# Reordering of the per-unit finish on the vector engine and of the edge-score matmuls on the tensor engine in the two-head attention layer

A Trainium2 kernel in raw Bass, reviewed for correctness before it was run.

## The reference

~~~python
import numpy as np
import jax
import jax.numpy as jnp
def _softmax(x, axis=-1):
    return jax.nn.softmax(x, axis=axis)
def _gelu(x):
    return jax.nn.gelu(x, approximate=True)
def _silu(x):
    return jax.nn.silu(x)
def _sigmoid(x):
    return jax.nn.sigmoid(x)
def _layernorm(x, axis=-1, eps=1e-05):
    m = jnp.mean(x, axis=axis, keepdims=True)
    v = jnp.var(x, axis=axis, keepdims=True)
    return (x - m) / jnp.sqrt(v + eps)
def _scatter_add(tgt, idx, src, axis=0):
    return tgt.at[idx].add(src)
def _segment_sum(src, seg, n):
    return jax.ops.segment_sum(src, seg, n)
kernel_name = 'mk_gnn_preln_d2_gnn_r8_af65fc'
def setup_inputs(seed: int=0):
    np.random.seed(seed)
    _w = jnp.asarray
    def _rec_inputs():
        import jax
        import jax.numpy as jnp
        _gk = jax.random.key(seed)
        x = -0.000202 + 1 * jax.random.normal(jax.random.fold_in(_gk, 1), (12500, 64), jnp.float32)
        _s = jax.random.randint(jax.random.fold_in(_gk, 2), (100000,), 0, 12500, jnp.int32)
        _d = jax.random.randint(jax.random.fold_in(_gk, 3), (100000,), 0, 12500, jnp.int32)
        _loop = jnp.arange(12500, dtype=jnp.int32)
        src = jnp.concatenate([_s, _d, _loop])
        dst = jnp.concatenate([_d, _s, _loop])
        _o = jnp.argsort(dst, stable=True)
        src = src[_o]
        dst = dst[_o]
        edge_attr_64 = -8.16379e-05 + 0.999858 * jax.random.normal(jax.random.fold_in(_gk, 12), (212500, 64), jnp.float32)
        return (x, src, dst, edge_attr_64)
    x, src, dst, edge_attr_64 = _rec_inputs()
    def _L0_gnn_setup():
        import jax, jax.numpy as jnp
        import numpy as np
        N_NODES = 12500
        N_EDGES = 200000
        IN_SIZE = 64
        OUT_SIZE = 64
        N_HEADS = 2
        NEG_SLOPE = 0.2
        BN_EPS = 1e-05
        key = jax.random.key(seed)
        ks = jax.random.split(key, 8)
        atom = jax.random.normal(ks[0], (N_NODES, IN_SIZE), dtype=jnp.float32)
        bond = jax.random.normal(ks[1], (N_EDGES, IN_SIZE), dtype=jnp.float32)
        W = jax.random.normal(ks[2], (IN_SIZE, OUT_SIZE * N_HEADS), dtype=jnp.float32) * 0.1
        attn_l = jax.random.normal(ks[3], (N_HEADS, OUT_SIZE), dtype=jnp.float32) * 0.1
        attn_r = jax.random.normal(ks[4], (N_HEADS, OUT_SIZE), dtype=jnp.float32) * 0.1
        bn_gamma = jnp.ones((OUT_SIZE,), dtype=jnp.float32)
        bn_beta = jnp.zeros((OUT_SIZE,), dtype=jnp.float32)
        src = jax.random.randint(ks[5], (N_EDGES,), 0, N_NODES, dtype=jnp.int32)
        dst = jax.random.randint(ks[6], (N_EDGES,), 0, N_NODES, dtype=jnp.int32)
        return {'atom': atom, 'bond': bond, 'W': W, 'attn_l': attn_l, 'attn_r': attn_r, 'bn_gamma': bn_gamma, 'bn_beta': bn_beta, 'src': src, 'dst': dst}
    _L0_gnn_all = _L0_gnn_setup()
    _L0_gnn_in = {k: v for k, v in _L0_gnn_all.items() if k in ('W', 'attn_l', 'attn_r', 'bn_gamma', 'bn_beta')}
    del _L0_gnn_all
    def _L1_gnn_setup():
        import jax, jax.numpy as jnp
        import numpy as np
        N_NODES = 6250
        N_EDGES = 100000
        D = 64
        NEG_SLOPE = 0.2
        def _gat_conv(x, src, dst, W, a_src, a_dst, b, n_nodes):
            h = x @ W
            alpha_s = h @ a_src
            alpha_d = h @ a_dst
            e = alpha_s[src] + alpha_d[dst]
            e = jnp.where(e > 0, e, NEG_SLOPE * e)
            m = jax.ops.segment_max(e, dst, num_segments=n_nodes)
            m = jnp.where(jnp.isfinite(m), m, 0.0)
            ex = jnp.exp(e - m[dst])
            s = jax.ops.segment_sum(ex, dst, num_segments=n_nodes)
            alpha = ex / (s[dst] + 1e-16)
            out = jax.ops.segment_sum(alpha[:, None] * h[src], dst, num_segments=n_nodes)
            return out + b
        def _add_self_loops(edge_index, n_nodes):
            loop = jnp.arange(n_nodes, dtype=edge_index.dtype)
            src = jnp.concatenate([edge_index[0], loop])
            dst = jnp.concatenate([edge_index[1], loop])
            return (src, dst)
        key = jax.random.key(seed)
        ks = jax.random.split(key, 16)
        x = jax.random.normal(ks[0], (N_NODES, D), dtype=jnp.float32)
        edge_index = jax.random.randint(ks[1], (2, N_EDGES), 0, N_NODES, dtype=jnp.int32)
        sc = 1.0 / np.sqrt(D)
        def lin(k):
            return jax.random.uniform(k, (D, D), jnp.float32, -sc, sc)
        def att(k):
            return jax.random.uniform(k, (D,), jnp.float32, -sc, sc)
        return {'x': x, 'edge_index': edge_index, 'W1': lin(ks[2]), 'a1s': att(ks[3]), 'a1d': att(ks[4]), 'b1': jnp.zeros((D,), jnp.float32), 'W2': lin(ks[5]), 'a2s': att(ks[6]), 'a2d': att(ks[7]), 'b2': jnp.zeros((D,), jnp.float32), 'W3': lin(ks[8]), 'a3s': att(ks[9]), 'a3d': att(ks[10]), 'b3': jnp.zeros((D,), jnp.float32)}
    _L1_gnn_all = _L1_gnn_setup()
    _L1_gnn_in = {k: v for k, v in _L1_gnn_all.items() if k in ('W1', 'a1s', 'a1d', 'b1', 'W2', 'a2s', 'a2d', 'b2', 'W3', 'a3s', 'a3d', 'b3')}
    del _L1_gnn_all
    return {'x': x, 'src': src, 'dst': dst, 'edge_attr_64': edge_attr_64, 'L0_gnn_W': _L0_gnn_in['W'], 'L0_gnn_attn_l': _L0_gnn_in['attn_l'], 'L0_gnn_attn_r': _L0_gnn_in['attn_r'], 'L0_gnn_bn_gamma': _L0_gnn_in['bn_gamma'], 'L0_gnn_bn_beta': _L0_gnn_in['bn_beta'], 'L1_gnn_W1': _L1_gnn_in['W1'], 'L1_gnn_a1s': _L1_gnn_in['a1s'], 'L1_gnn_a1d': _L1_gnn_in['a1d'], 'L1_gnn_b1': _L1_gnn_in['b1'], 'L1_gnn_W2': _L1_gnn_in['W2'], 'L1_gnn_a2s': _L1_gnn_in['a2s'], 'L1_gnn_a2d': _L1_gnn_in['a2d'], 'L1_gnn_b2': _L1_gnn_in['b2'], 'L1_gnn_W3': _L1_gnn_in['W3'], 'L1_gnn_a3s': _L1_gnn_in['a3s'], 'L1_gnn_a3d': _L1_gnn_in['a3d'], 'L1_gnn_b3': _L1_gnn_in['b3']}
def reference(x, src, dst, edge_attr_64, L0_gnn_W, L0_gnn_attn_l, L0_gnn_attn_r, L0_gnn_bn_gamma, L0_gnn_bn_beta, L1_gnn_W1, L1_gnn_a1s, L1_gnn_a1d, L1_gnn_b1, L1_gnn_W2, L1_gnn_a2s, L1_gnn_a2d, L1_gnn_b2, L1_gnn_W3, L1_gnn_a3s, L1_gnn_a3d, L1_gnn_b3):
    import jax
    import jax.numpy as jnp
    def _L0_gnn_ref(atom, bond, W, attn_l, attn_r, bn_gamma, bn_beta, src, dst):
        import jax, jax.numpy as jnp
        import numpy as np
        N_NODES = 12500
        N_EDGES = 200000
        IN_SIZE = 64
        OUT_SIZE = 64
        N_HEADS = 2
        NEG_SLOPE = 0.2
        BN_EPS = 1e-05
        N = atom.shape[0]
        H, D = attn_l.shape
        h_edge = ((atom[src] + bond) @ W).reshape(-1, H, D)
        h_node = (atom @ W).reshape(-1, H, D)
        el = jnp.einsum('ehd,hd->eh', h_edge, attn_l)
        er = jnp.einsum('nhd,hd->nh', h_node, attn_r)
        s = el + er[dst]
        s = jnp.where(s > 0, s, NEG_SLOPE * s)
        smax = jax.ops.segment_max(s, dst, num_segments=N)
        ex = jnp.exp(s - smax[dst])
        denom = jax.ops.segment_sum(ex, dst, num_segments=N)
        alpha = ex / denom[dst]
        ft = jax.ops.segment_sum(h_edge * alpha[..., None], dst, num_segments=N)
        h = ft.mean(axis=1)
        mu = h.mean(axis=0)
        var = h.var(axis=0)
        h = (h - mu) / jnp.sqrt(var + BN_EPS) * bn_gamma + bn_beta
        h = jax.nn.relu(h)
        return h
    def _L1_gnn_ref(x, edge_index, W1, a1s, a1d, b1, W2, a2s, a2d, b2, W3, a3s, a3d, b3):
        import jax, jax.numpy as jnp
        import numpy as np
        N_NODES = 6250
        N_EDGES = 100000
        D = 64
        NEG_SLOPE = 0.2
        def _gat_conv(x, src, dst, W, a_src, a_dst, b, n_nodes):
            h = x @ W
            alpha_s = h @ a_src
            alpha_d = h @ a_dst
            e = alpha_s[src] + alpha_d[dst]
            e = jnp.where(e > 0, e, NEG_SLOPE * e)
            m = jax.ops.segment_max(e, dst, num_segments=n_nodes)
            m = jnp.where(jnp.isfinite(m), m, 0.0)
            ex = jnp.exp(e - m[dst])
            s = jax.ops.segment_sum(ex, dst, num_segments=n_nodes)
            alpha = ex / (s[dst] + 1e-16)
            out = jax.ops.segment_sum(alpha[:, None] * h[src], dst, num_segments=n_nodes)
            return out + b
        def _add_self_loops(edge_index, n_nodes):
            loop = jnp.arange(n_nodes, dtype=edge_index.dtype)
            src = jnp.concatenate([edge_index[0], loop])
            dst = jnp.concatenate([edge_index[1], loop])
            return (src, dst)
        n = x.shape[0]
        src, dst = _add_self_loops(edge_index, n)
        h = _gat_conv(x, src, dst, W1, a1s, a1d, b1, n)
        h = jax.nn.relu(h)
        h = _gat_conv(h, src, dst, W2, a2s, a2d, b2, n)
        h = jax.nn.relu(h)
        return _gat_conv(h, src, dst, W3, a3s, a3d, b3, n)
    edge_index = jnp.stack([src, dst])
    h = jnp.maximum(_layernorm(x, axis=-1), 0.0)
    x = x + _L0_gnn_ref(h, edge_attr_64, L0_gnn_W, L0_gnn_attn_l, L0_gnn_attn_r, L0_gnn_bn_gamma, L0_gnn_bn_beta, src, dst)
    h = jnp.maximum(_layernorm(x, axis=-1), 0.0)
    x = x + _L1_gnn_ref(h, edge_index, L1_gnn_W1, L1_gnn_a1s, L1_gnn_a1d, L1_gnn_b1, L1_gnn_W2, L1_gnn_a2s, L1_gnn_a2d, L1_gnn_b2, L1_gnn_W3, L1_gnn_a3s, L1_gnn_a3d, L1_gnn_b3)
    return x
_drawn_inputs = setup_inputs
def setup_inputs(seed=0):
    import zlib
    import numpy as np
    out = dict(_drawn_inputs(seed))
    spreads = {'L0_gnn_bn_gamma': (1.0, 0.2),
     'L0_gnn_bn_beta': (0.0, 0.1),
     'L1_gnn_b1': (0.0, 0.8),
     'L1_gnn_b2': (0.0, 0.281),
     'L1_gnn_b3': (0.0, 0.1)}
    factors = {'L1_gnn_a1s': 8.0,
     'L1_gnn_a1d': 64.0,
     'L1_gnn_W2': 3.038,
     'L1_gnn_a2s': 63.779,
     'L1_gnn_a2d': 59.845,
     'L1_gnn_a3s': 64.0,
     'L1_gnn_a3d': 64.0}
    for name, (base, spread) in spreads.items():
        noise = np.random.default_rng([zlib.crc32(name.encode()), seed]).standard_normal(out[name].shape)
        drawn = base * np.exp(spread * noise) if base else spread * noise
        out[name] = jnp.asarray(drawn.astype(out[name].dtype))
    for name, factor in factors.items():
        out[name] = (out[name] * factor).astype(out[name].dtype)
    return out
~~~

## The kernel before

This version passed the check below.

Parts that the change does not touch are left out, as marked.

~~~python
from contextlib import ExitStack
import concourse.bass as bass
from concourse import mybir
F32 = mybir.dt.float32
I32 = mybir.dt.int32
BF16 = mybir.dt.bfloat16
ALU = mybir.AluOpType
ACT = mybir.ActivationFunctionType
AX = mybir.AxisListType
P = 128
D = 64
NB = 125
Q = 18
CAP = P * Q
GROUP = 4
BANK = 512
CHUNKS = -(-Q // GROUP)
SLOPE = 0.2
EPS = 1e-5
BIG = float(2 ** 80)
ROW = D + 2
def bcast(ap, axis, count):
# ... lines 23 to 28 left out
class Constants:
    def __init__(self, nc, ctx):
        def sb(name, shape, dt=F32):
            return ctx.enter_context(nc.sbuf_tensor(name, shape, dt))
# ... lines 33 to 39 left out
    def sem(self, name):
        self.taken.append(self.nc.alloc_semaphore(name=name))
# ... lines 42 to 58 left out
def list_units(nc, con, dst, unit_ints, unit_floats, n_nodes, n_edges):
# ... lines 60 to 65 left out
    with ExitStack() as ctx:
        def sb(name, shape, dt=F32):
            return ctx.enter_context(nc.sbuf_tensor(name, shape, dt))
        def ps(name):
            return ctx.enter_context(nc.psum_tensor(name, [P, BANK], F32))
# ... lines 71 to 113 left out
        MADE = 13
# ... lines 115 to 273 left out
def first_nodes(nc, con, x, attn_l, attn_r, w, table, heads, n_nodes):
    nb = n_nodes // NB
    with ExitStack() as ctx:
        def sb(name, shape, dt=F32):
            return ctx.enter_context(nc.sbuf_tensor(name, shape, dt))
        def ps(name):
            return ctx.enter_context(nc.psum_tensor(name, [P, BANK], F32))
# ... lines 281 to 336 left out
def middle_nodes(nc, con, x, h0, gamma, beta, w, a_src, a_dst, x_mid, table, n_nodes):
    nb = n_nodes // NB
    with ExitStack() as ctx:
        def sb(name, shape, dt=F32):
            return ctx.enter_context(nc.sbuf_tensor(name, shape, dt))
        def ps(name):
            return ctx.enter_context(nc.psum_tensor(name, [P, BANK], F32))
# ... lines 344 to 413 left out
def attention_layer(nc, con, name, units, src, dst, table, out, edge_attr=None, attn_l=None, w_out=None,
                    bias=None, residual=None, next_weights=None):
    unit_ints, unit_floats = units
    first = edge_attr is not None
    heads = 2 if first else 1
    row = D + 2 * heads
    part = D + 1
    vals = 2 * heads
    out_cols = D if (first or residual is not None) else ROW
    OUT_LAG = 3 if residual is None else 2
    PARTS = 3
    SCORE_AT = BANK // 2
    PROJ_AT = P
    MAX_AT = BANK // 2
    with ExitStack() as ctx:
        def sb(tag, shape, dt=F32):
            return ctx.enter_context(nc.sbuf_tensor(f"{name}_{tag}", shape, dt))
        def ps(tag):
            return ctx.enter_context(nc.psum_tensor(f"{name}_{tag}", [P, BANK], F32))
# ... lines 433 to 465 left out
        result_t = sb("result_t", [heads * D, NB])
        if first:
            edges = two(sb, "edges", [P, Q, D])
            pairs_t = sb("pairs_t", [P, Q // 2, P])
# ... lines 470 to 500 left out
        split_made, expanded, logits_made, weights_made = (
            sem("split_made"), sem("expanded"), sem("logits_made"), sem("weights_made"))
        rows_weighted, aggregated = sem("rows_weighted"), sem("aggregated")
        result_made, result_turned, result_copied, projected, out_made = (
            sem("result_made"), sem("result_turned"), sem("result_copied"), sem("projected"), sem("out_made"))
        def last_pair(eng):
            last = eng.value_load(con.last_unit[0:1, 0:1], min_val=0, max_val=unit_ints.shape[0] - 3)
            return eng.snap(last // 2)
        def unit_pairs(eng):
            return eng.snap(last_pair(eng) + 1)
        with nc.Block() as block:
            @block.sync
            def _(sp):
                last = last_pair(sp)
                pairs = sp.snap(last + 1)
                def node0_of(ints):
                    return sp.value_load(ints[0:1, 0:1], min_val=0, max_val=table.shape[0] - NB)
                def window(array, edge0):
                    return array[bass.ds(edge0, CAP)].rearrange("(p t) -> p t", p=P)
                def wait_used(sem, value, wait):
                    if wait:
                        wait_apart(sp, sem, value, passed_sp)
                def load_unit(u, h, k, wait):
                    sp.dma_start(unit_int[h][:, :], unit_ints[bass.ds(u, 1), :]).then_inc(int_loaded[h], 16)
                    wait_apart(sp, int_loaded[h], 16 * k + 16, passed_sp)
                    node0 = node0_of(unit_int[h])
                    edge0 = sp.value_load(unit_int[h][0:1, 1:2], min_val=0, max_val=src.shape[0] - CAP)
                    wait_used(gathered[h], 16 * Q * k, wait)
                    sp.dma_start(idx[h][:, :], window(src, edge0)).then_inc(idx_loaded[h], 16)
                    wait_used(onehot_built, 2 * k + h - 1, wait)
                    sp.dma_start(dst_ids[h][:, :], window(dst, edge0)).then_inc(meta_loaded[h], 16)
                    wait_used(rows_weighted, 2 * k + h - 1, wait)
                    sp.dma_start(unit_par[h][:, :], unit_floats[bass.ds(u, 1), :].to_broadcast([P, 4])
                                 ).then_inc(meta_loaded[h], 16)
                    if first:
                        sp.dma_start(edges[h][:, :, :], edge_attr[bass.ds(edge0, CAP), :]
                                     .rearrange("(p t) d -> p t d", p=P)).then_inc(edges_loaded[h], 16)
                    sp.dma_start(own[h][:, :], table[bass.ds(node0, NB), :]).then_inc(own_loaded[h], 16)
                def load_residual(n, h):
                    if residual is not None:
                        node0 = node0_of(unit_int[h])
                        if not (isinstance(n, int) and n == 0):
                            wait_apart(sp, out_made, n, passed_sp)
                        sp.dma_start(res_sb[h][:, :], residual[bass.ds(node0, NB), :]
                                     ).then_inc(res_loaded[h], 16)
                def store(u, h, k):
                    sp.dma_start(store_int[:, :], unit_ints[bass.ds(u, 1), :]).then_inc(store_int_loaded, 16)
                    wait_apart(sp, store_int_loaded, 16 * u + 16, passed_sp)
                    node0 = node0_of(store_int)
                    wait_apart(sp, stored[1 - h], 16 * k + 32 + 16 * h, passed_sp)
                    wait_apart(sp, out_made, u + OUT_LAG, passed_sp)
                    sp.dma_start(out[bass.ds(node0, NB), :], out_sb[h][:, :]).then_inc(stored[h], 16)
                if first:
                    for half in range(2):
                        sp.dma_start(w_cols[half * D:(half + 1) * D, :], w_out).then_inc(w_loaded, 16)
                        sp.dma_start(w_heads[half * D:(half + 1) * D, :], w_out[:, half * D:(half + 1) * D]
                                     ).then_inc(w_loaded, 16)
                    sp.dma_start(al[:, :], attn_l.rearrange("h d -> (h d)").partition_broadcast(P)
                                 ).then_inc(w_loaded, 16)
                else:
                    sp.dma_start(bias_sb[:, :], bias.partition_broadcast(NB)).then_inc(w_loaded, 16)
                    if next_weights:
                        load_extended(sp, ext, *next_weights, w_loaded)
                for h in range(2):
                    sp.sem_inc(stored[h], 32)
                sp.sem_inc(res_loaded[1], 16)
                load_unit(0, 0, 0, False)
                load_unit(1, 1, 0, False)
                for h in range(2):
                    load_residual(h, h)
                    load_unit(2 + h, h, 1, True)
                with sp.Fori(0, last) as i:
                    for h in range(2):
                        n = sp.snap(2 * i + 2 + h)
                        load_residual(n, h)
                        load_unit(n + 2, h, i + 2, True)
                        store(sp.snap(2 * i + h), h, i)
                for h in range(2):
                    store(sp.snap(2 * last + h), h, last)
                for h in range(2):
                    wait_apart(sp, idx_loaded[h], 16 * pairs + 16, passed_sp)
                    wait_apart(sp, meta_loaded[h], 32 * pairs + 32, passed_sp)
                    wait_apart(sp, own_loaded[h], 16 * pairs + 16, passed_sp)
                    if first:
                        wait_apart(sp, edges_loaded[h], 16 * pairs + 16, passed_sp)
                    wait_apart(sp, stored[h], 16 * pairs + 32, passed_sp)
            @block.gpsimd
            def _(gp):
                pairs = unit_pairs(gp)
                with gp.Fori(0, pairs) as i:
                    for h in range(2):
                        gp.wait_ge(rows_taken[h], i + 1)
                        wait_apart(gp, idx_loaded[h], 16 * i + 16, passed_gp)
                        for t in range(Q):
                            gp.indirect_dma_start(rows_in[h][:, t, :], None, table[:, :],
                                                  bass.IndirectOffsetOnAxis(ap=idx[h][:, t:t + 1], axis=0)
                                                  ).then_inc(gathered[h], 16)
            @block.vector
            def _(ve):
                pairs = unit_pairs(ve)
                STEPS = 20 if first else 23
                ve.wait_ge(w_loaded, 5 * 16 if first else 4 * 16 if next_weights else 16)
                if first:
                    step = own_steps(ve, w_made)
                    step(ve.tensor_tensor(al[:, :], al[:, :], w_cols[:, :], ALU.mult))
                    step(ve.tensor_reduce(wl[:, :], al[:, :].rearrange("p (h d) -> p h d", h=heads), AX.X,
                                          ALU.add))
                    step(ve.memset(pair_w[:, :], 0.0))
                    step(ve.tensor_copy(pair_w[0:D, 0:heads], wl[0:D, :]))
                    step(ve.tensor_copy(pair_w[D:P, heads:2 * heads], wl[D:P, :]))
                elif next_weights:
                    make_extended(ve, own_steps(ve, w_made), ext)
                step = own_steps(ve, state_set)
                step(ve.memset(acc[:, :], 0.0))
                step(ve.memset(rescale[1][:, :], 0.0))
                step(ve.memset(max_state[:, :], 0.0))
                step(ve.memset(ps_acc[0:NB, 0:heads * part], 0.0))
                if residual is not None:
                    step(ve.memset(res_sb[1][:, :], 0.0))
                step(ve.memset(ps_out[:, :], 0.0))
                ve.sem_inc(result_turned, 1)
                def build_onehot(n, k, h):
                    ve.wait_ge(meta_loaded[h], 32 * k + 32)
                    ve.tensor_scalar(dst_local[:, :], dst_ids[h][:, :], unit_par[h][:, 0:1], None,
                                     ALU.subtract).then_inc(local_made, 1)
                    ve.wait_ge(local_made, n + 1)
                    ve.tensor_tensor(onehot[h][:, :, :], bcast(con.iota_nodes[:, :], 1, Q),
                                     bcast(dst_local[:, :], 2, NB), ALU.is_equal).then_inc(onehot_built, 1)
                def finish(i, h, n, step):
                    ve.wait_ge(weights_made, 2 * n + 2)
                    for hd in range(heads):
                        span = slice(hd * part, (hd + 1) * part)
                        step(ve.scalar_tensor_tensor(acc[:, span], acc[:, span], rescale[1 - h][:, hd:hd + 1],
                                                     ps_acc[0:NB, span], ALU.mult, ALU.add))
                    step(ve.tensor_scalar(inverse[:, :], acc[:, D::part], 1e-16, None, ALU.add))
                    step(ve.reciprocal(inverse[:, :], inverse[:, :]))
                    if first:
                        step(ve.tensor_scalar(result[:, 0:D], acc[:, 0:D], inverse[:, 0:1], None, ALU.mult))
                        ve.tensor_scalar(result[:, D:2 * D], acc[:, part:part + D], inverse[:, 1:2], None,
                                         ALU.mult).then_inc(result_made, 1)
                        return
                    ve.scalar_tensor_tensor(result[:, :], acc[:, 0:D], inverse[:, 0:1], bias_sb[:, :],
                                            ALU.mult, ALU.add).then_inc(result_made, 1)
                    if residual is not None:
                        ve.wait_ge(result_made, n + 1)
                        ve.wait_ge(res_loaded[1 - h], 16 * i + 16)
                        ve.wait_ge(stored[1 - h], 16 * i + 16 + 16 * h)
                        ve.tensor_tensor(out_sb[1 - h][:, :], result[:, :], res_sb[1 - h][:, :], ALU.add
                                         ).then_inc(out_made, 1)
                def begin(h, step):
                    carries, begins, low = (unit_par[h][0:NB, k:k + 1] for k in (1, 2, 3))
                    step(ve.tensor_copy(node_vals[:, 0:heads], own[h][:, D + heads:row]))
                    if first:
                        step(ve.tensor_scalar(max_before[:, :], max_state[:, :], carries, low, ALU.mult, ALU.add))
                        return
                    step(ve.tensor_tensor(self_max[:, :], own[h][:, D:D + 1], own[h][:, D + 1:D + 2], ALU.add))
                    step(ve.scalar_tensor_tensor(self_max[:, :], self_max[:, :], SLOPE, self_max[:, :],
                                                 ALU.mult, ALU.max))
                    step(ve.tensor_scalar(self_max[:, :], self_max[:, :], begins, None, ALU.mult))
                    step(ve.scalar_tensor_tensor(max_before[:, :], max_state[:, :], carries, self_max[:, :],
                                                 ALU.mult, ALU.add))
                def begin_sums(h, step):
                    carries, begins = (unit_par[h][0:NB, k:k + 1] for k in (1, 2))
                    ve.tensor_scalar(self_row[:, 0:D], own[h][:, 0:D], begins, None, ALU.mult)
                    step(ve.tensor_copy(self_row[:, D:part], begins))
                    step(ve.scalar_tensor_tensor(acc[:, :], acc[:, :], carries, self_row[:, :],
                                                 ALU.mult, ALU.add))
                def weigh(i, h, n, k_next, step):
                    ve.wait_ge(gathered[h], 16 * Q * i + 16 * Q)
                    ve.wait_ge(own_loaded[h], 16 * i + 16)
                    if first:
                        ve.wait_ge(scores_copied, n + 1)
                        ve.wait_ge(edges_loaded[h], 16 * i + 16)
                        ve.tensor_tensor(scores_sum[:, :, :], edge_scores[:, :, :], rows_in[h][:, :, D:D + heads],
                                         ALU.add).then_inc(scores_ready, 1)
                        ve.tensor_tensor(edges[h][:, :, :], edges[h][:, :, :], rows_in[h][:, :, 0:D], ALU.add
                                         ).then_inc(rows_taken[h], 1)
                    begin(h, step)
                    ve.wait_ge(aggregated, n + 1)
                    build_onehot(n + 1, k_next, 1 - h)
                    finish(i, h, n, step)
                    if not first:
                        begin_sums(h, step)
                    for hd in range(heads):
                        ve.wait_ge(masked_made, heads * n + hd + 1)
                        ve.tensor_reduce(column_max[:, hd, :], masked[:, hd, :, :].rearrange("p t n -> p n t"),
                                         AX.X, ALU.max).then_inc(columns_maxed, 1)
                    ve.wait_ge(maxima_turned, n + 1)
                    step(ve.tensor_reduce(max_src[:, :], ps_acc[0:NB, MAX_AT:MAX_AT + heads * P]
                                          .rearrange("p (h e) -> p h e", h=heads), AX.X, ALU.max))
                    step(ve.tensor_tensor(max_unit[:, :], node_vals[:, 0:heads], max_src[:, :], ALU.add))
                    step(ve.scalar_tensor_tensor(max_unit[:, :], max_unit[:, :], SLOPE, max_unit[:, :],
                                                 ALU.mult, ALU.max))
                    step(ve.tensor_tensor(node_vals[:, heads:vals], max_before[:, :], max_unit[:, :], ALU.max))
                    step(ve.tensor_copy(node_split[:, 0, :], node_vals[:, :]))
                    step(ve.tensor_tensor(rest[:, :], node_vals[:, :], node_split[:, 0, :], ALU.subtract))
                    step(ve.tensor_copy(node_split[:, 1, :], rest[:, :]))
                    ve.tensor_tensor(node_split[:, 2, :], rest[:, :], node_split[:, 1, :], ALU.subtract
                                     ).then_inc(split_made, 1)
                    step(ve.tensor_tensor(rescale[h][:, :], max_before[:, :], node_vals[:, heads:vals],
                                          ALU.subtract))
                    step(ve.tensor_copy(max_state[:, :], node_vals[:, heads:vals]))
                    ve.wait_ge(expanded, n + 1)
                    step(ve.tensor_reduce(edge_vals[:, :, :], ps_edge[:, 0:Q * PARTS * vals]
                                          .rearrange("p (t s k) -> p t k s", s=PARTS, k=vals), AX.X, ALU.add))
                    scores = scores_sum[:, :, :] if first else rows_in[h][:, :, D:D + 1]
                    step(ve.tensor_tensor(logits[:, :, :], scores, edge_vals[:, :, 0:heads], ALU.add))
                    step(ve.scalar_tensor_tensor(logits[:, :, :], logits[:, :, :], SLOPE, logits[:, :, :],
                                                 ALU.mult, ALU.max))
                    step(ve.tensor_tensor(logits[:, :, :], logits[:, :, :], edge_vals[:, :, heads:vals],
                                          ALU.subtract))
                    ve.tensor_scalar(logits[:, :, :], logits[:, :, :], 0.0, None, ALU.min).then_inc(logits_made, 1)
                    ve.wait_ge(weights_made, 2 * n + 3)
                    rows = edges[h] if first else rows_in[h]
                    for hd in range(heads):
                        ins = ve.tensor_tensor(weighted[:, :, hd * part:hd * part + D], rows[:, :, 0:D],
                                               bcast(weights[:, :, hd], 2, D), ALU.mult)
                    if not first:
                        ins.then_inc(rows_taken[h], 1)
                    ve.tensor_copy(weighted[:, :, D::part], weights[:, :, :]).then_inc(rows_weighted, 1)
                for h in range(2):
                    ve.sem_inc(rows_taken[h], 1)
                build_onehot(0, 0, 0)
                with ve.Fori(0, pairs) as i:
                    for h in range(2):
                        n = ve.snap(2 * i + h)
                        step = own_steps(ve, chain, ve.snap(n * STEPS))
                        weigh(i, h, n, i + h, step)
                        assert step.taken() == STEPS, step.taken()
                n = ve.snap(2 * pairs)
                ve.wait_ge(aggregated, n + 1)
                finish(pairs, 0, n, own_steps(ve, chain, ve.snap(n * STEPS)))
            @block.scalar
            def _(ac):
                pairs = unit_pairs(ac)
                def copy_pairs(n):
                    ac.wait_ge(pairs_turned, n + 1)
                    for j0 in range(0, Q // 2, GROUP):
                        j1 = min(j0 + GROUP, Q // 2)
                        ins = ac.activation(
                            pairs_t[:, j0:j1, :],
                            ps_big[j0 // GROUP][:, 0:(j1 - j0) * P].rearrange("p (j e) -> p j e", e=P),
                            ACT.Copy)
                    ins.then_inc(pairs_copied, 1)
                def copy_scores(n):
                    ac.wait_ge(scored, n + 1)
                    ac.activation(edge_scores[:, :, :], ps_out[:, SCORE_AT:SCORE_AT + Q * heads]
                                  .rearrange("p (t k) -> p t k", k=heads), ACT.Copy
                                  ).then_inc(scores_copied, 1)
                def make_mask(n, h):
                    ac.wait_ge(onehot_built, n + 1)
                    ac.activation(mask[:, :, :], onehot[h][:, :, :], ACT.Copy, bias=-BIG, scale=BIG
                                  ).then_inc(mask_made, 1)
                def copy_result(n):
                    if residual is None:
                        ac.wait_ge(result_turned, n + 1)
                        ac.activation(result_t[:, :], ps_out[0:heads * D, 0:NB], ACT.Copy if first else ACT.Relu
                                      ).then_inc(result_copied, 1)
                def copy_out(i, h, n):
                    if residual is None:
                        ac.wait_ge(projected, n + 1)
                        ac.wait_ge(stored[h], 16 * i + 16)
                        ac.activation(out_sb[h][:, :], ps_out[0:NB, PROJ_AT:PROJ_AT + out_cols], ACT.Copy,
                                      scale=1.0 / heads).then_inc(out_made, 1)
                ac.sem_inc(weights_made, 1)
                ac.wait_ge(state_set, 2)
                ac.activation(rescale[1][:, :], rescale[1][:, :], ACT.Exp).then_inc(weights_made, 1)
                if first:
                    copy_pairs(0)
                    copy_scores(0)
                make_mask(0, 0)
                with ac.Fori(0, pairs) as i:
                    for h in range(2):
                        n = ac.snap(2 * i + h)
                        ac.wait_ge(mask_made, n + 1)
                        if first:
                            ac.wait_ge(scores_ready, n + 1)
                        else:
                            ac.wait_ge(gathered[h], 16 * Q * i + 16 * Q)
                        for hd in range(heads):
                            for t in range(Q):
                                score = scores_sum[:, t, hd:hd + 1] if first else rows_in[h][:, t, D:D + 1]
                                ins = ac.activation(masked[:, hd, t, :], mask[:, t, :], ACT.Identity, bias=score)
                            ins.then_inc(masked_made, 1)
                        ac.wait_ge(turned, n + 1)
                        for g in range(CHUNKS):
                            cols = len(chunk_cols(g)) * P
                            ins = ac.activation(onehot_t[:, g * BANK:g * BANK + cols], ps_big[g][0:NB, 0:cols],
                                                ACT.Copy)
                        ins.then_inc(onehot_copied, 1)
                        copy_result(n)
                        if first:
                            copy_pairs(n + 1)
                        if not first:
                            ac.wait_ge(masked_made, n + 1)
                            make_mask(n + 1, 1 - h)
                        ac.wait_ge(logits_made, n + 1)
                        ac.activation(weights[:, :, :], logits[:, :, :], ACT.Exp).then_inc(weights_made, 1)
                        ac.activation(rescale[h][:, :], rescale[h][:, :], ACT.Exp).then_inc(weights_made, 1)
                        copy_out(i, h, n)
                        if first:
                            copy_scores(n + 1)
                            make_mask(n + 1, 1 - h)
                for h in range(2):
                    n = ac.snap(2 * pairs + h)
                    copy_result(n)
                    copy_out(pairs, h, n)
            @block.tensor
            def _(te):
                pairs = unit_pairs(te)
                def turn_pairs(n, k, h):
                    te.wait_ge(edges_loaded[h], 16 * k + 16)
                    for j in range(Q // 2):
                        ins = te.transpose(ps_big[j // GROUP][:, j % GROUP * P:(j % GROUP + 1) * P],
                                           edges[h][:, 2 * j:2 * j + 2, :].rearrange("p t d -> p (t d)"),
                                           con.ident[:, :])
                    ins.then_inc(pairs_turned, 1)
                def score_pairs(n):
                    te.wait_ge(pairs_copied, n + 1)
                    for j in range(Q // 2):
                        at = SCORE_AT + 2 * heads * j
                        ins = te.matmul(ps_out[:, at:at + 2 * heads], pairs_t[:, j, :], pair_w[:, :])
                    ins.then_inc(scored, 1)
                def turn_onehot(n, h):
                    te.wait_ge(onehot_built, n + 1)
                    for t in range(Q):
                        ins = te.transpose(ps_big[t // GROUP][0:NB, t % GROUP * P:(t % GROUP + 1) * P],
                                           onehot[h][:, t, :], con.ident[:, :])
                    ins.then_inc(turned, 1)
                def project(n):
                    if residual is None:
                        te.wait_ge(result_copied, n + 1)
                        te.matmul(ps_out[0:NB, PROJ_AT:PROJ_AT + out_cols], result_t[:, :],
                                  w_heads[:, :] if first else ext[0][:, :]).then_inc(projected, 1)
                def turn_result(n):
                    if residual is None:
                        te.wait_ge(out_made, n + 1)
                        wait_apart(te, result_made, n + 1, passed_te)
                        te.transpose(ps_out[0:heads * D, 0:NB], result[:, :], con.ident[0:NB, 0:NB]
                                     ).then_inc(result_turned, 1)
                te.sem_inc(aggregated, 1)
                te.wait_ge(result_turned, 1)
                if first:
                    te.wait_ge(w_made, 5)
                    turn_pairs(0, 0, 0)
                    score_pairs(0)
                elif next_weights:
                    te.wait_ge(w_made, 4)
                turn_onehot(0, 0)
                with te.Fori(0, pairs) as i:
                    for h in range(2):
                        n = te.snap(2 * i + h)
                        te.wait_ge(onehot_copied, n + 1)
                        if first:
                            turn_pairs(n + 1, i + h, 1 - h)
                        te.wait_ge(columns_maxed, heads * n + heads)
                        for hd in range(heads):
                            ins = te.transpose(ps_acc[0:NB, MAX_AT + hd * P:MAX_AT + (hd + 1) * P],
                                               column_max[:, hd, :], con.ident[:, :])
                        ins.then_inc(maxima_turned, 1)
                        if first:
                            score_pairs(n + 1)
                        te.wait_ge(split_made, n + 1)
                        for t in range(Q):
                            ins = te.matmul(ps_edge[:, PARTS * vals * t:PARTS * vals * (t + 1)],
                                            onehot_t[:, t * P:(t + 1) * P],
                                            node_split[:, :, :].rearrange("p s k -> p (s k)"))
                        ins.then_inc(expanded, 1)
                        project(n)
                        turn_onehot(n + 1, 1 - h)
                        if first:
                            te.wait_ge(scores_copied, n + 2)
                        turn_result(n)
                        te.wait_ge(rows_weighted, n + 1)
                        for t in range(Q):
                            ins = te.matmul(ps_acc[0:NB, 0:heads * part], onehot[h][:, t, :], weighted[:, t, :],
                                            start=t == 0, stop=t == Q - 1)
                        ins.then_inc(aggregated, 1)
                n = te.snap(2 * pairs)
                project(n)
                turn_result(n)
                project(te.snap(n + 1))
def graph_network(nc, n_nodes, n_edges, x, src, dst, edge_attr, w0, attn_l, attn_r, gamma, beta, w1, a1s,
                  a1d, b1, w2, a2s, a2d, b2, w3, a3s, a3d, b3, out):
    blocks = n_nodes // NB
    rounds = -(-n_edges // CAP)
    grid = -(-(blocks * rounds + 2) // P) * P
    def dram(name, shape, dt=F32):
        return nc.dram_tensor(name, shape, dt).ap()
    unit_ints, unit_floats = dram("unit_ints", (grid, 2), I32), dram("unit_floats", (grid, 4))
    h_in = dram("h_in", (n_nodes, D + 4))
    h_heads, x_mid = dram("h_heads", (n_nodes, D)), dram("x_mid", (n_nodes, D))
    tables = [dram(f"table{k}", (n_nodes, ROW)) for k in range(3)]
    units = unit_ints, unit_floats
    with ExitStack() as ctx:
        con = Constants(nc, ctx)
        list_units(nc, con, dst, unit_ints, unit_floats, n_nodes, n_edges)
        con.end_phase()
        first_nodes(nc, con, x, attn_l, attn_r, w0, h_in, 2, n_nodes)
        con.end_phase()
        attention_layer(nc, con, "heads", units, src, dst, h_in, h_heads,
                        edge_attr=edge_attr, attn_l=attn_l, w_out=w0)
        con.end_phase()
        middle_nodes(nc, con, x, h_heads, gamma, beta, w1, a1s, a1d, x_mid, tables[0], n_nodes)
        plain = [(b1, (w2, a2s, a2d)), (b2, (w3, a3s, a3d)), (b3, None)]
        for k, (bias, following) in enumerate(plain):
            con.end_phase()
            attention_layer(nc, con, f"plain{k}", units, src, dst, tables[k],
                            tables[k + 1] if following else out, bias=bias, next_weights=following,
                            residual=None if following else x_mid)
NAMES = ["x", "src", "dst", "edge_attr_64", "L0_gnn_W", "L0_gnn_attn_l", "L0_gnn_attn_r", "L0_gnn_bn_gamma",
         "L0_gnn_bn_beta", "L1_gnn_W1", "L1_gnn_a1s", "L1_gnn_a1d", "L1_gnn_b1", "L1_gnn_W2", "L1_gnn_a2s",
         "L1_gnn_a2d", "L1_gnn_b2", "L1_gnn_W3", "L1_gnn_a3s", "L1_gnn_a3d", "L1_gnn_b3"]
def kernel(**inputs):
    import numpy as np
    import concourse.bacc as bacc
    from concourse.bass_utils import run_bass_kernel_spmd
    arrays = {name: np.ascontiguousarray(inputs[name]) for name in NAMES}
    n_nodes, n_edges = arrays["x"].shape[0], arrays["src"].shape[0]
    for name, fill in (("src", 0), ("dst", 2 * n_nodes), ("edge_attr_64", 0)):
        a = arrays[name]
        arrays[name] = np.concatenate([a, np.full((CAP,) + a.shape[1:], fill, a.dtype)])
    nc = bacc.Bacc("TRN2", target_bir_lowering=False, num_devices=1)
    args = [nc.dram_tensor("in_" + name, arrays[name].shape, mybir.dt.from_np(arrays[name].dtype),
                           kind="ExternalInput").ap() for name in NAMES]
    out = nc.dram_tensor("out", (n_nodes, D), F32, kind="ExternalOutput").ap()
    graph_network(nc, n_nodes, n_edges, *args, out)
    r = run_bass_kernel_spmd(nc, [{"in_" + name: arrays[name] for name in NAMES}], core_ids=[0])
    return r.results[0]["out"]
~~~

## The change

In the first (two-head) attention layer, the column maxima are what the tensor engine waits for next, so the change has the vector engine compute them before it finishes the previous unit's sums. The finish then fills the time in which the maxima are turned. On the tensor engine, the next unit's edge-score matmuls move behind the expansion matmuls and the projection, so that these no longer wait for the pair copies. The single-head layers keep their order.

~~~diff
--- before.py
+++ after.py
@@ -677,15 +677,17 @@
                                          ).then_inc(rows_taken[h], 1)
                     begin(h, step)
                     ve.wait_ge(aggregated, n + 1)
                     build_onehot(n + 1, k_next, 1 - h)
-                    finish(i, h, n, step)
                     if not first:
+                        finish(i, h, n, step)
                         begin_sums(h, step)
                     for hd in range(heads):
                         ve.wait_ge(masked_made, heads * n + hd + 1)
                         ve.tensor_reduce(column_max[:, hd, :], masked[:, hd, :, :].rearrange("p t n -> p n t"),
                                          AX.X, ALU.max).then_inc(columns_maxed, 1)
+                    if first:
+                        finish(i, h, n, step)
                     ve.wait_ge(maxima_turned, n + 1)
                     step(ve.tensor_reduce(max_src[:, :], ps_acc[0:NB, MAX_AT:MAX_AT + heads * P]
                                           .rearrange("p (h e) -> p h e", h=heads), AX.X, ALU.max))
                     step(ve.tensor_tensor(max_unit[:, :], node_vals[:, 0:heads], max_src[:, :], ALU.add))
@@ -857,17 +859,17 @@
                         for hd in range(heads):
                             ins = te.transpose(ps_acc[0:NB, MAX_AT + hd * P:MAX_AT + (hd + 1) * P],
                                                column_max[:, hd, :], con.ident[:, :])
                         ins.then_inc(maxima_turned, 1)
-                        if first:
-                            score_pairs(n + 1)
                         te.wait_ge(split_made, n + 1)
                         for t in range(Q):
                             ins = te.matmul(ps_edge[:, PARTS * vals * t:PARTS * vals * (t + 1)],
                                             onehot_t[:, t * P:(t + 1) * P],
                                             node_split[:, :, :].rearrange("p s k -> p (s k)"))
                         ins.then_inc(expanded, 1)
                         project(n)
+                        if first:
+                            score_pairs(n + 1)
                         turn_onehot(n + 1, 1 - h)
                         if first:
                             te.wait_ge(scores_copied, n + 2)
                         turn_result(n)
~~~

## The check

The check is the build for the chip, then a run in the instruction-level simulator with its race detector on. The run must end, and the outputs must be finite and agree with the reference within bounds. The ways it can end:

A. it passes
B. a data race: two accesses to the same memory (SBUF, PSUM or DRAM) that nothing orders, a PSUM bank conflict among them
C. a semaphore race: a wait that different increments can meet, or an increment or clear that is not ordered with a wait and can change what the wait sees
D. deadlock or hang: instructions wait on each other for ever, whether the build finds the cycle, the simulator stops, or the run times out
E. NaN or inf turns up in an output or on the way
F. wrong values: finite, but they differ from the reference by more than the check allows
G. a read of memory that was never written or still holds another tile's data, or an access out of bounds
H. the build refuses the kernel: no space, an operand or instruction that the hardware rules do not allow, or a check of the builder such as low-precision accumulation
I. the chip stops the program with an error

## The review, before the run

The riskiest parts are the two PSUM banks that different engines share, because the change moves accesses across the semaphores that kept those engines apart.

**`ps_acc` (least trusted).** `ps()` gives `[P, BANK]` F32, which is exactly one 2 KiB bank.
- With two heads, columns 0:130 hold the sums and `MAX_AT` = 256 puts the turned maxima in columns 256:512 of the same bank.
- `finish` reads `ps_acc[0:NB, span]` on the vector engine, twice.
- The tensor engine writes `ps_acc[0:NB, MAX_AT + hd * P:...]` once `te.wait_ge(columns_maxed, heads * n + heads)` passes.
- Before the change, `finish` ran ahead of both `tensor_reduce(...).then_inc(columns_maxed, 1)`, so that count also meant the bank had been read.
- Now both increments come first. At n=0 `columns_maxed` reaches 2, which releases the transposes.
- The vector engine then passes `weights_made` >= 2, already met by the `sem_inc` and the initial exp, and reads the sums.
- The next wait between the two engines is `maxima_turned`, which comes after `finish`. The earlier `aggregated` wait orders only the previous matmuls.
- Nothing therefore orders the transposes with the two `scalar_tensor_tensor` reads. Partitions 0:125 are the same on both sides and only the columns differ.
- The Trainium skill's "PSUM — Partial Sum Buffer" page says that a tensor-engine write and a vector read on one bank and quadrant collide even at disjoint columns. The order is missing on every trip, and the two accesses are likely to be close in time.

**`ps_out`.** This is also one bank: result at 0:125, projection at 128:192, scores at 256:292.
- Before the change, `score_pairs(n + 1)` preceded `project(n)`, so `ac.wait_ge(projected, n + 1)` in `copy_out` covered the score writes too.
- Now `projected` fires first, and nine score matmuls then write the bank.
- ScalarE reaches `copy_out(n)` through `logits_made`, which needs only `expanded`. Its read of `PROJ_AT` is unordered with those matmuls.
- `copy_scores(n + 1)` waits for `scored`, but it comes after `copy_out(n)`.
- The surrounding code shows that the bank is the unit being protected. `te.wait_ge(scores_copied, n + 2)` and `te.wait_ge(out_made, n + 1)` stand before `turn_result`, although its columns overlap neither the scores nor the projection.

**Checked and found safe:**
- `ps_big`: `score_pairs(n + 1)` still precedes `turn_onehot(n + 1)`, so its `pairs_copied` >= n+2 wait still protects the pair transposes from being overwritten.
- `pairs_t`: `copy_pairs(n + 1)` waits for `pairs_turned` n+2, which the tensor engine issues after `score_pairs(n)`.
- `result`: `finish(n)` still follows `aggregated` >= n+1, which is issued after `turn_result(n - 1)` has read it.
- `rescale[1 - h]`: `finish` still waits for `weights_made` 2n+2, met by the previous trip, and the later `weigh` step writes the other half.
- `column_max`: the vector engine waited for `maxima_turned` n in the previous trip before overwriting it.
- `acc` against the next aggregation: `rows_weighted` still follows `finish`, so the overwrite of columns 0:130 stays ordered.
- Step count: the same instructions pass through `step`, so `STEPS` = 20 still holds.
- Deadlock: `finish(n)` needs only earlier products. `project(n)` needs `copy_result(n)`, which precedes `copy_pairs(n + 1)` on ScalarE. `score_pairs(n + 1)` follows and feeds `copy_scores(n + 1)`. No cycle appears.
- Semaphore totals per trip are unchanged, and each moved semaphore keeps its one producer.
- Arithmetic, shapes and initialisation are unchanged. The single-head layers run the same sequence as before.

The values would probably come out right if no collision were modelled, because the columns are disjoint and each accumulation group is closed. A detector that treats a bank as the conflict unit should report the first-layer `ps_acc` pair, or else the `ps_out` pair.

Chances: A 7%, B 86%, C 2%, D 2%, E 0%, F 1%, G 1%, H 0%, I 1%.

Forecast: B

## The result

The version failed with a data race.

~~~text
PsumBankConflict: PSUM bank conflict (core 0): PE WRITE(heads_ps_acc) and the earlier DVE READ(heads_ps_acc) both use PSUM bank 6, partitions 0-31, and nothing orders them: the earlier instruction is DVE instruction #63 and engine PE is only synchronized with DVE instructions through #62. Two engines may not access one 2048-byte PSUM bank within the same 32-partition quadrant at the same time, reads included and whether or not their bytes overlap (here partitions 0-124 on DVE and 0-124 on PE): the bank is one single-ported RAM per partition and the hardware does not arbitrate. On trn2 the NEFF runs to completion and NRT reports TRAINIUM_NC_ERROR_TYPE_PSUM_COLLISION (NRT_EXEC_COMPLETED_WITH_ERR, code 1004), a colliding read can return corrupted data and a colliding Activation or DVE write is mostly dropped; measured for every pairing of a PE write, an Activation read or write and a DVE read or write in one block, clean across quadrants and across banks. Order the two with a semaphore wait, or put them on different banks. (neuron-cc's scheduler fences such pairs, in a pass concourse does not run; Tile serializes the accesses to each PSUM bank.)
Prior Instruction I-1456 : DVE TensorScalarPtr wait:S[heads_weights_made]>=R[DVE_tmp_1451] out=[dt.float32@heads_acc_set:[[130, 125], [1, 65]]] in=[dt.float32@heads_acc_set:[[130, 125], [1, 65]], dt.float32@heads_rescale1_set:[[2, 125], [1, 1]], dt.float32@heads_ps_acc_set:[[512, 125], [1, 65]]] op0=AluOpType.mult reverse0=False op1=AluOpType.add reverse1=False apply_transpose=False is_tensor_scalar_addr=False is_scalar_tensor_tensor=True is_tensor_tensor_scan=False negate_second_output=False  update:S[heads_chain]++1
Current Instruction I-1976 :  PE Matmult wait:S[heads_columns_maxed]>=R[PE_tmp_1973] out=[dt.float32@heads_ps_acc_set+256:[[512, 125], [1, 128]]] in=[dt.float32@ident_set:[[128, 128], [1, 128]], dt.float32@heads_column_max_set:[[250, 128], [1, 125]]] start_tensor_calc=True stop_tensor_calc=True is_transpose=True tile_size=(128, 128) tile_position=(0, 0) 
~~~

## The repair

A later version passed the same check. Against the failing version:

~~~diff
--- before.py
+++ after.py
@@ -679,35 +679,35 @@
                     ve.wait_ge(aggregated, n + 1)
                     build_onehot(n + 1, k_next, 1 - h)
                     if not first:
                         finish(i, h, n, step)
                         begin_sums(h, step)
                     for hd in range(heads):
                         ve.wait_ge(masked_made, heads * n + hd + 1)
                         ve.tensor_reduce(column_max[:, hd, :], masked[:, hd, :, :].rearrange("p t n -> p n t"),
                                          AX.X, ALU.max).then_inc(columns_maxed, 1)
-                    if first:
-                        finish(i, h, n, step)
                     ve.wait_ge(maxima_turned, n + 1)
                     step(ve.tensor_reduce(max_src[:, :], ps_acc[0:NB, MAX_AT:MAX_AT + heads * P]
                                           .rearrange("p (h e) -> p h e", h=heads), AX.X, ALU.max))
                     step(ve.tensor_tensor(max_unit[:, :], node_vals[:, 0:heads], max_src[:, :], ALU.add))
                     step(ve.scalar_tensor_tensor(max_unit[:, :], max_unit[:, :], SLOPE, max_unit[:, :],
                                                  ALU.mult, ALU.max))
                     step(ve.tensor_tensor(node_vals[:, heads:vals], max_before[:, :], max_unit[:, :], ALU.max))
                     step(ve.tensor_copy(node_split[:, 0, :], node_vals[:, :]))
                     step(ve.tensor_tensor(rest[:, :], node_vals[:, :], node_split[:, 0, :], ALU.subtract))
                     step(ve.tensor_copy(node_split[:, 1, :], rest[:, :]))
                     ve.tensor_tensor(node_split[:, 2, :], rest[:, :], node_split[:, 1, :], ALU.subtract
                                      ).then_inc(split_made, 1)
                     step(ve.tensor_tensor(rescale[h][:, :], max_before[:, :], node_vals[:, heads:vals],
                                           ALU.subtract))
                     step(ve.tensor_copy(max_state[:, :], node_vals[:, heads:vals]))
+                    if first:
+                        finish(i, h, n, step)
                     ve.wait_ge(expanded, n + 1)
                     step(ve.tensor_reduce(edge_vals[:, :, :], ps_edge[:, 0:Q * PARTS * vals]
                                           .rearrange("p (t s k) -> p t k s", s=PARTS, k=vals), AX.X, ALU.add))
                     scores = scores_sum[:, :, :] if first else rows_in[h][:, :, D:D + 1]
                     step(ve.tensor_tensor(logits[:, :, :], scores, edge_vals[:, :, 0:heads], ALU.add))
                     step(ve.scalar_tensor_tensor(logits[:, :, :], logits[:, :, :], SLOPE, logits[:, :, :],
                                                  ALU.mult, ALU.max))
                     step(ve.tensor_tensor(logits[:, :, :], logits[:, :, :], edge_vals[:, :, heads:vals],
                                           ALU.subtract))
@@ -793,22 +793,24 @@
                         copy_result(n)
                         if first:
                             copy_pairs(n + 1)
                         if not first:
                             ac.wait_ge(masked_made, n + 1)
                             make_mask(n + 1, 1 - h)
                         ac.wait_ge(logits_made, n + 1)
                         ac.activation(weights[:, :, :], logits[:, :, :], ACT.Exp).then_inc(weights_made, 1)
                         ac.activation(rescale[h][:, :], rescale[h][:, :], ACT.Exp).then_inc(weights_made, 1)
+                        if first:
+                            make_mask(n + 1, 1 - h)
+                            ac.wait_ge(scored, n + 2)
                         copy_out(i, h, n)
                         if first:
                             copy_scores(n + 1)
-                            make_mask(n + 1, 1 - h)
                 for h in range(2):
                     n = ac.snap(2 * pairs + h)
                     copy_result(n)
                     copy_out(pairs, h, n)
             @block.tensor
             def _(te):
                 pairs = unit_pairs(te)
                 def turn_pairs(n, k, h):
                     te.wait_ge(edges_loaded[h], 16 * k + 16)
~~~

## Which parts matter

Each of these was run through the same check:

- only the part of the repair at lines 688 to 689 (from `if first:`) of the failing version: was refused by the build ("AssertionError: 15 /   line 927, in kernel: graph_network(nc, n_nodes, n_edges, *args, out) /   line 901, in graph_network: attention_layer(nc, con, "heads", units, src, dst, h_in, h_heads,")
- only the part of the repair at lines 705 to 705 (from `ve.wait_ge(expanded, n + 1)`) of the failing version: was refused by the build ("AssertionError: 25 /   line 931, in kernel: graph_network(nc, n_nodes, n_edges, *args, out) /   line 905, in graph_network: attention_layer(nc, con, "heads", units, src, dst, h_in, h_heads,")
- the repair without its part at lines 688 to 689 (from `if first:`) of the failing version: was refused by the build ("AssertionError: 25 /   line 933, in kernel: graph_network(nc, n_nodes, n_edges, *args, out) /   line 907, in graph_network: attention_layer(nc, con, "heads", units, src, dst, h_in, h_heads,")
- the repair without its part at lines 705 to 705 (from `ve.wait_ge(expanded, n + 1)`) of the failing version: was refused by the build ("AssertionError: 15 /   line 929, in kernel: graph_network(nc, n_nodes, n_edges, *args, out) /   line 903, in graph_network: attention_layer(nc, con, "heads", units, src, dst, h_in, h_heads,")
- the repair without its part at lines 802 to 802 (from `copy_out(i, h, n)`) of the failing version: failed with a data race ("PsumBankConflict: PSUM bank conflict (core 0): Activation READ(heads_ps_out) and the earlier PE WRITE(heads_ps_out) both use PSUM bank 7, partitions 0-31, and nothing orders them: the earlier instruction is PE instruction #353 and engine Activation is only synchronized with PE instructions through #344. Two engines may not access one 2048-byte PSUM bank within the same 32-partition quadrant at the same time, reads included and whether or not their bytes overlap (here partitions 0-127 on PE and 0-124 on Activation): the bank is one single-ported RAM per p")
- the repair without its part at lines 805 to 805 (from `make_mask(n + 1, 1 - h)`) of the failing version: failed with a data race ("RaceCondition: Single-core race (core 0) / WRITE(heads_mask) without proper synchronization with prior op WRITE(heads_mask) which is Activation instruction #107, but this WRITE is only synchronized with Activation instructions through #104. / Prior Instruction I-1792 : ACT Activation wait:S[heads_onehot_built]>=R[Activation_tmp_1782] out=[dt.bfloat16@heads_mask_set:[[2250, 128], [1, 2250]]] in=[dt.float32@heads_onehot1_set:[[2250, 128], [1, 2250]], -1208925819614629200000000, 1208925819614629200000000, 0] func=ActivationFunctionType.Copy  update:S[heads_")

## Why

**The fault.** In the two-head layer the change moves `finish(i, h, n, step)` below the loop that ends in `AX.X, ALU.max).then_inc(columns_maxed, 1)`. `finish` reads `ps_acc[0:NB, span]` on the vector engine, once per head. The tensor engine writes the turned maxima to `ps_acc[0:NB, MAX_AT + hd * P:MAX_AT + (hd + 1) * P]`. The sums use columns 0:130 and the maxima columns 256:512, but `ps()` makes a tensor of `BANK` = 512 fp32 values, which is one 2 KiB bank.

The last wait before the transposes is `te.wait_ge(columns_maxed, heads * n + heads)`. In the old order `finish` stood before both increments, so that wait also covered its reads. In the new order the second column maximum releases the tensor engine, and the vector engine's first read of the sums comes after it in program order. `ve.wait_ge(maxima_turned, n + 1)` comes after `finish`, and `aggregated` orders only the earlier matmuls.

The message fits this. The vector instruction writes columns 0:65 of `acc` and reads `rescale1`, so it is head 0 in an `h` = 0 half. The tensor write is at offset 256, the head-0 transpose. The tensor engine is synchronized through #62, and the read is #63.

**A second fault of the same kind.** The change also puts `score_pairs(n + 1)` after `project(n)`. The `projected` increment now fires before nine score matmuls write `ps_out`. `copy_out` on ScalarE waits for `projected` and reads `ps_out` in the same bank. The report on the failing version names the `ps_acc` pair and not this one.

**What the repair does.** `finish` moves again, to just after `step(ve.tensor_copy(max_state[:, :], node_vals[:, heads:vals]))`.
- By then `maxima_turned` has been waited for, so the transposes are done.
- The next tensor write of `ps_acc` waits for `rows_weighted`, which the vector engine increments after `finish`.
- The reads are therefore ordered on both sides, which is a cure. They can still run beside the expansion matmuls, which write `ps_edge`.

`ac.wait_ge(scored, n + 2)` before `copy_out` orders the projection read after the score matmuls. The tensor engine's next write to `ps_out` is in `turn_result(n)`, behind `scores_copied` >= n+2 and `out_made` >= n+1. That is a cure too, and the tensor engine's new order stays.

**What the partial runs show.**
- Without the part at 802, the check reports a conflict on `ps_out`, between an Activation read and an earlier PE write, and no longer one on `ps_acc`. The gap from #344 to #353 is nine, which fits the `Q // 2` = 9 score matmuls following `project`. That run also has no `make_mask(n + 1, 1 - h)` in this layer, since the old call is deleted at 805, but that call stood after `copy_out` in the failing version.
- The four runs with half of the `finish` move (688 or 705) stop at the build with 15 or 25 where `STEPS` is 20. `finish` takes five steps here. They show that the two parts are one move and say nothing about the race.
- Without the part at 805, `make_mask` is issued twice per unit, and the check reports two unordered writes of `mask`. That deletion completes the move of `make_mask` and has no part in the fault.

**Not settled.** No run adds only the `scored` wait and leaves `make_mask` where it was. By the code the earlier `make_mask` looks like useful work before the wait, but its need was not tested. A repair that puts `score_pairs(n + 1)` back before `te.wait_ge(split_made, n + 1)` instead of adding the wait was not run either.

## On a chip

Yes, whenever the two accesses overlap in time: the Trainium skill's "PSUM — Partial Sum Buffer" page reports that a tensor-engine write and a vector-engine read on one bank and quadrant raise `PSUM_COLLISION`, end with status 1004 and can return wrong data to the reader, even at disjoint columns. In the code the same column maximum that releases the transposes is directly followed by the first read of `finish`, so an overlap is likely. No chip run of this kernel is shown.

## The review in hindsight

The review was right on both the letter and the place. The deciding step was to ask what `columns_maxed` had covered before the move: "Before the change, `finish` ran ahead of both" increments, "so that count also meant the bank had been read." It then looked for another wait between the two engines, found `maxima_turned` after `finish` and `aggregated`, which covers only the previous matmul group, before it, and treated the bank rather than the columns as the thing to protect. The tool named exactly that pair.

Its second suspicion, `copy_out` against the moved score matmuls on `ps_out`, was confirmed by the run of the repair without the part at 802.

One small flaw: the safe line headed "`acc` against the next aggregation" speaks of "the overwrite of columns 0:130". The next aggregation overwrites those columns of `ps_acc`; `acc` is a separate SBUF tensor that it does not write. The conclusion about `rows_weighted` still holds.

## What to carry to other kernels

When an instruction moves past a semaphore increment, list everything that increment used to vouch for, including reads of other columns in the same PSUM bank. Check the order per bank and 32-partition quadrant, not per column, for every pair of engines that touches the bank. A matmul moved behind a signalled one needs the same question: a reader that waits for the earlier signal alone no longer waits for the moved writes. After the first conflict is cured, look at the other half of the reordering: here the report on the failing version named one conflict, and the second showed in a run where the first was cured.
